# A change to a kernel

A Trainium2 kernel in raw Bass. Each change is traced through the code before it is run; then its result is given, and at the end why.

## The inputs

From the reference program:

~~~python
kernel_name = 'mk_seq_preln_d4_jaxref_r8_d32b67'
~~~

The reference program's inputs, by name, type and shape:

~~~text
L0_attn_hidden_states: float32 [2, 1024, 128]
L0_attn_w_attn: float32 [128, 384]
L0_attn_b_attn: float32 [384]
L0_attn_w_proj: float32 [128, 128]
L0_attn_b_proj: float32 [128]
L0_ffn_w_gate: int32 [384, 128]
L0_ffn_w_up: int32 [384, 128]
L0_ffn_w_down: int32 [128, 384]
L1_attn_Wq: float32 [128, 128]
L1_attn_bq: float32 [128]
L1_attn_Wk: float32 [128, 128]
L1_attn_bk: float32 [128]
L1_attn_Wv: float32 [128, 128]
L1_attn_bv: float32 [128]
L1_ffn_base_W: float32 [128, 128]
L1_ffn_base_b: float32 [128]
L1_ffn_shared_A: float32 [16, 128]
L1_ffn_shared_B: float32 [128, 16]
L1_ffn_routed_A: float32 [6, 16, 128]
L1_ffn_routed_B: float32 [6, 128, 16]
L1_ffn_router_W: float32 [6, 128]
L1_ffn_router_b: float32 [6]
L2_attn_Wq: float32 [128, 128]
L2_attn_bq: float32 [128]
L2_attn_Wk: float32 [128, 128]
L2_attn_bk: float32 [128]
L2_attn_Wv: float32 [128, 128]
L2_attn_bv: float32 [128]
L2_attn_Wo: float32 [128, 128]
L2_attn_bo: float32 [128]
L2_ffn_gate_w: float32 [128, 8]
L2_ffn_w1: float32 [8, 128, 256]
L2_ffn_b1: float32 [8, 256]
L2_ffn_w2: float32 [8, 256, 128]
L2_ffn_b2: float32 [8, 128]
L2_ffn_ln_g: float32 [8, 128]
L2_ffn_ln_b: float32 [8, 128]
L3_attn_W_qkv: float32 [128, 3072]
L3_attn_RF: float32 [16, 64, 64]
L3_attn_W_out: float32 [1024, 128]
L3_attn_b_out: float32 [128]
L3_ffn_gate_w: float32 [8, 128]
L3_ffn_w1: float32 [8, 512, 128]
L3_ffn_w2: float32 [8, 128, 512]
L3_ffn_w3: float32 [8, 512, 128]
~~~

## The kernel

This version passes the check below. Parts that the changes do not touch are left out, as marked.

~~~python
import collections
import itertools
from contextlib import ExitStack
import numpy as np
import concourse.bass as bass
from concourse import mybir
F32 = mybir.dt.float32
BF16 = mybir.dt.bfloat16
F32R = mybir.dt.float32r
I32 = mybir.dt.int32
ALU = mybir.AluOpType
ACT = mybir.ActivationFunctionType
AX = mybir.AxisListType
P = 128
B, S, D = 2, 1024, 128
T = B * S
NT = T // P
CH = 512
NC = T // CH
TPC = CH // P
# ... lines 21 to 28 stand in the diff
        self.nc, self.m, self.k, self.before, self.biased, self.counted = nc, m, k, before, biased, counted
# ... lines 30 to 36 stand in the diff
        return NC * self.biased + c + 1
    def split_xnT(self):
        self.split = tuple(self.m.rounded.take(name, [P, T], F32R) for name in ("x_high", "x_low"))
        self.m.splits += 1
        return self.split
    def split_value(self, c):
        return NC * self.splits_before + c + 1
    def loads(self, n):
        area = self.k % 2
        self.m.loads[area] += n
        return self.m.loaded[area], 16 * self.m.loads[area]
    def done(self, c):
        return NC * self.counted + c + 1
    def after(self, dve, c):
        self.statistics(dve, c)
        if c and self.early:
            self.normalise(dve, c - 1)
    def vector(self, dve):
        while self.counted_stats < NC:
            self.statistics(dve, self.counted_stats)
        while self.counted_xn < NC:
            self.normalise(dve, self.counted_xn)
    def statistics(self, dve, c):
        nc, m = self.nc, self.m
        assert c == self.counted_stats
        self.counted_stats += 1
        dve.wait_ge(*self.before.ready[c])
        for t in range(c * TPC, (c + 1) * TPC):
            last = nc.vector.bn_stats(m.stats[:, t, :], m.x[:, t, :])
        last.then_inc(m.ln_var, 1)
        dve.wait_ge(m.ln_var, 2 * self.value(c) - 1)
        for t in range(c * TPC, (c + 1) * TPC):
            last = nc.vector.bn_aggr(m.meanvar[:, t, :], m.stats[:, t, :])
        last.then_inc(m.ln_var, 1)
    def normalise(self, dve, c):
        nc, m = self.nc, self.m
        self.counted_xn += 1
        dve.wait_ge(m.ln_rstd, 2 * self.value(c))
        for t in range(c * TPC, (c + 1) * TPC):
            last = nc.vector.tensor_scalar(m.xn[:, t, :], m.x[:, t, :], m.meanvar[:, t, 0:1],
                                           m.rstd[:, t:t + 1], ALU.subtract, ALU.mult)
        last.then_inc(m.ln_xn, 1)
    def gpsimd(self, pool, bias):
# ... lines 80 to 91 stand in the diff
                high, low = self.split
                pool.wait_ge(m.x_high_set, self.split_value(c))
# ... lines 94 to 99 stand in the diff
            pool.wait_ge(m.consts_in, 16 * (2 + len(BIASES)))
        xs = m.x[:, c * TPC:(c + 1) * TPC, :]
        pool.wait_ge(m.ln_xn, self.value(c))
# ... lines 103 to 113 stand in the diff
            if n >= len(self.banks):
                pe.wait_ge(m.ln_xnT, self.value(n - len(self.banks)))
            for j in range(TPC):
                last = nc.tensor.transpose(m.ps[:, self.banks[n % len(self.banks)], j * P:(j + 1) * P], m.xn[:, n * TPC + j, :], m.ident[:, :])
            last.then_inc(m.ln_turned, 1)
            self.turned += 1
        pe.wait_ge(m.ln_xnT, self.value(c))
        if self.split:
            pe.wait_ge(m.x_low_set, self.split_value(c))
    def copy_xnT(self, act, c):
        nc, m = self.nc, self.m
        while self.copied < min(c + 1, NC):
            n = self.copied
            act.wait_ge(m.ln_turned, self.value(n))
            nc.scalar.activation(m.xnT[:, n * CH:(n + 1) * CH], m.ps[:, self.banks[n % len(self.banks)], :], ACT.Copy).then_inc(m.ln_xnT, 1)
            if self.split:
                act.wait_ge(m.ln_xnT, self.value(n))
                nc.scalar.activation(self.split[0][:, n * CH:(n + 1) * CH], m.xnT[:, n * CH:(n + 1) * CH], ACT.Copy).then_inc(m.x_high_set, 1)
            self.copied += 1
def l0_attn(nc, m, A, sem, sb, norm):
    H, HD, PAD, GH = 16, 8, 32, 4
    G = H // GH
    UNITS = B * G
    TB = S // P
# ... lines 138 to 155 left out
    before = sb("l0a_before", [P, 2, P], BF16)
# ... lines 157 to 193 left out
    def probs(g):
        i = g % RING
        return m.xnT[:, :].rearrange("p (h n) -> p h n", h=GH) if i == 0 else ring[:, i - 1, :, :]
# ... lines 197 to 205 left out
    def pieces_at():
        at = {}
        for u in range(1, UNITS):
# ... lines 209 to 212 left out
            for h, t in zip(range(first, end), span):
                gone += t
                while n < NP and (spent + cost[n] / 2) * sum(span) <= gone * sum(cost):
# ... lines 216 to 218 left out
            assert n == NP
# ... lines 220 to 261 left out
    BANK, FREED, EXPS = {}, {}, {}
# ... lines 263 to 288 left out
    def sync(sp):
# ... lines 290 to 295 left out
        sp.dma_start(before[:, :, :], A["L0_attn_before"]).then_inc(w_in, 16)
# ... lines 297 to 344 left out
    def gpsimd(pool):
        pool.wait_ge(w_in, w_all)
        nc.gpsimd.tensor_scalar(logw[:, :], weight[:, :], 1e-30, None, ALU.max).then_inc(log_steps, 1)
        pool.wait_ge(log_steps, 2)
        nc.gpsimd.tensor_scalar(logw[:, :], logw[:, :], 1 / SCALE, None, ALU.mult).then_inc(log_steps, 1)
        nc.gpsimd.tensor_scalar(masked[:, :], weight[:, :], 0.0, -1e30, ALU.is_le, ALU.mult).then_inc(log_steps, 1)
        pool.wait_ge(log_steps, 4)
        nc.gpsimd.tensor_tensor(logw[:, :], logw[:, :], masked[:, :], ALU.add).then_inc(log_steps, 1)
        pool.wait_ge(log_steps, 6)
        nc.gpsimd.tensor_tensor(log_low, logw[:, :], log_high.bitcast(F32), ALU.subtract).then_inc(log_steps, 1)
        for u in range(UNITS):
            for n in range(NG):
                for p in range(2):
                    if u * HALVES + 2 * n + p in BY_POOL:
                        weigh(pool, u, n, p)
    def tensor(pe):
        pe.wait_ge(w_in, w_all)
        for c in range(NC):
            norm.wait_xnT(pe, c)
            for j in range(2):
# ... lines 365 to 367 left out
                nc.tensor.matmul(m.ps[:, n % 4, :], w[:, j, :], m.xnT[:, c * CH:(c + 1) * CH], start=True, stop=True).then_inc(p_mm, 1)
            if c:
                pe.wait_ge(v_set, c)
            for t in range(c * TPC, (c + 1) * TPC):
                mm = nc.tensor.matmul(m.ps[:, 4, t % TPC * P:(t % TPC + 1) * P], m.xnT[:, t * P:(t + 1) * P], w[:, 2, :], start=True, stop=True)
# ... lines 373 to 380 left out
        def scores_by_query(u, n):
# ... lines 382 to 388 left out
            if kind == "diagonal":
                for e in range(2):
                    nc.tensor.matmul(m.ps[:, bank + e, :], identb[:, :], before[:, 0, :].unsqueeze(1).broadcast_to([P, TPC, P]),
                                     start=True, stop=False, skip_group_check=True)
                for i in range(TPC):
                    b = slice((at * TPC + i) * P, (at * TPC + i + 1) * P)
                    for e in range(2):
                        rows = slice(HALF * e, HALF * e + STACKED)
                        mm = nc.tensor.matmul(m.ps[:, bank + e, i * P:(i + 1) * P], qs[rows, u % BUFS, pair, b], ks[rows, u % BUFS, pair, b],
                                              start=False, stop=True, skip_group_check=True)
            else:
                wd = piece_width(n)
                for e in range(2):
                    rows = slice(HALF * e, HALF * e + STACKED)
# ... lines 403 to 411 left out
        def scores_by_key(u, at):
# ... lines 413 to 421 left out
            for e in range(2):
                rows = slice(HALF * e, HALF * e + LONG)
# ... lines 424 to 434 left out
            if with_mask:
                for e in range(2):
                    nc.tensor.matmul(m.ps[:, BANK[h, e], wd - P:wd], identb[:, :], before[:, 1, :], start=False, stop=True,
# ... lines 438 to 477 left out
    def scalar(act):
        def high(n):
            cs = slice(n // 2 % 2 * CH, (n // 2 % 2 + 1) * CH)
# ... lines 481 to 484 left out
            nc.scalar.activation(parts[:, 0, n % 2, cs], m.ps[:, n % 4, :], ACT.Identity, bias=bqk[:, n % 2:n % 2 + 1]).then_inc(high_set, 1)
        def mid(n):
            cs = slice(n // 2 % 2 * CH, (n // 2 % 2 + 1) * CH)
# ... lines 488 to 530 left out
    def vector(dve, after):
        def left_of_high(n):
            c = n // 2
            cs = slice(c % 2 * CH, (c % 2 + 1) * CH)
# ... lines 535 to 540 left out
        for n in range(2 * NC):
            c = n // 2
            cs = slice(c % 2 * CH, (c % 2 + 1) * CH)
# ... lines 544 to 554 left out
        dve.wait_ge(m.ln_xnT, norm.value(NC - 1))
        nc.vector.memset(m.ps[:, 7, :], 0.0).then_inc(cleared, 1)
        def maximum(u, n):
# ... lines 558 to 560 left out
            heads = slice(2 * pair, 2 * pair + 2)
# ... lines 562 to 584 left out
        def divide(u, qc):
# ... lines 586 to 588 left out
            turned = m.ps[:, BANK["turn_num", u, qc], :].rearrange("p (t h e) -> p t h e", h=GH, e=PAD)
            r = rec[:, k % 2, :].rearrange("p (t h) -> p t h", h=GH)
            nc.vector.reciprocal(r, turned[:, :, :, HD]).then_inc(rec_set, 1)
            dve.wait_ge(rec_set, k + 1)
            t0 = b * TB + qc * TPC
            nc.vector.tensor_tensor(o[:, t0:t0 + TPC, g * GH * HD:(g + 1) * GH * HD].rearrange("p t (h e) -> p t h e", e=HD),
                                    turned[:, :, :, 0:HD], r.unsqueeze(3).broadcast_to([P, TPC, GH, HD]), ALU.mult).then_inc(o_set, 1)
# ... lines 596 to 612 left out
    return Part([(x_done, norm.done(c)) for c in range(NC)], tensor=tensor, vector=vector, scalar=scalar, gpsimd=gpsimd, sync=sync,
                before_norm={"gpsimd": set_ones}, bias="L0_attn_b_proj")
def l0_ffn(nc, m, A, sem, sb, norm):
# ... lines 616 to 636 left out
    def tensor(pe):
        def gates(c):
            norm.wait_xnT(pe, c)
            cs = slice(c * CH, (c + 1) * CH)
# ... lines 641 to 683 left out
    return Part([(x_done, norm.done(c)) for c in range(NC)], tensor=tensor, vector=vector, scalar=scalar, sync=sync,
                before_norm={"scalar": widen})
def l1_attn(nc, m, A, sem, sb, norm):
# ... lines 687 to 695 left out
    bias = sb("l1a_bias", [P, 5, D])
# ... lines 697 to 708 left out
    def sync(sp):
# ... lines 710 to 714 left out
        sp.dma_start(bias[:, 0, :], A["L1_attn_bkv"][0:1, :].broadcast_to([P, D])).then_inc(w_in, 16)
        sp.dma_start(bias[:, 1, :], A["L1_attn_bkv"][1:2, :].broadcast_to([P, D])).then_inc(w_in, 16)
        sp.dma_start(bias[:, 4, :], A["L1_attn_bkv"][1:2, :].broadcast_to([P, D])).then_inc(w_in, 16)
# ... lines 718 to 729 left out
    def take_rotated(act):
        act.wait_ge(rot_mm, 1)
        nc.scalar.activation(w[:, 2:4, :].rearrange("p a b -> p (a b)"), m.ps[:, 0, 0:2 * P], ACT.Copy)
        nc.scalar.activation(bias[:, 2:4, :].rearrange("p a b -> p (a b)"), m.ps[:, 0, 2 * P:4 * P], ACT.Copy).then_inc(rot_set, 1)
    def tensor(pe):
        pe.wait_ge(rot_set, 1)
        for n, t in enumerate(ORDER):
# ... lines 737 to 741 left out
            nc.tensor.matmul(m.ps[:, n % 4, 0:width], m.xnT[:, t * P:(t + 1) * P], cols, start=True, stop=True).then_inc(mm_done, 1)
    def scalar(act):
        norm.copy_xnT(act, NC - 1)
        for half in range(2):
            act.wait_ge(step, STEPS * half + 4)
            nc.scalar.activation(ex[:, :, :], sc[:, :, :], ACT.Exp, scale=SCALE).then_inc(exps, 1)
    STEPS = 11
    def vector(dve, after):
        count = [0]
        def then(ins):
            ins.then_inc(step, 1)
            count[0] += 1
            dve.wait_ge(step, count[0])
        for n, t in enumerate(ORDER):
            dve.wait_ge(mm_done, n + 1)
            dst, k, b0 = (kv0[:, t, :, :], 2, 0) if t < HB else (qkv1[:, t - HB, :, :], 3, 2)
            nc.vector.tensor_tensor(dst, m.ps[:, n % 4, 0:k * D].rearrange("p (a d) -> p a d", d=D), bias[:, b0:b0 + k, :],
                                    ALU.add).then_inc(taken, 1)
        for half in range(2):
            dve.wait_ge(taken, 8 * half + 8)
            hs = slice(half * TPC, (half + 1) * TPC)
# ... lines 763 to 787 left out
            assert count[0] == STEPS * (half + 1)
        after(dve, 2)
        after(dve, 3)
    return Part([(x_done, 1), (x_done, 2), (step, STEPS), (step, 2 * STEPS)], tensor=tensor, vector=vector, scalar=scalar, sync=sync,
                before_norm={"vector": widen, "tensor": rotate, "scalar": take_rotated})
def l1_ffn(nc, m, A, sem, sb, norm):
    E, R = 6, 16
# ... lines 795 to 809 left out
    h_set, turned, hT_set = sem("l1f_h_set"), sem("l1f_turned"), sem("l1f_hT_set")
# ... lines 811 to 815 left out
    def tensor(pe):
        pe.wait_ge(w_in, w_all)
        for c in range(NC):
            norm.wait_xnT(pe, c)
            for j in range(TPC):
                t = c * TPC + j
                mm = nc.tensor.matmul(m.ps[:, c, j * W:(j + 1) * W], m.xnT[:, t * P:(t + 1) * P], wa[:, :], start=True, stop=True)
            mm.then_inc(h_mm, 1)
        norm.wait_xnT(pe, NC - 1)
        for c in range(NC + 1):
            if c < NC:
# ... lines 827 to 831 left out
                mm.then_inc(turned, 1)
            if c:
# ... lines 834 to 837 left out
                for j in range(TPC):
                    t = b * TPC + j
                    y = m.ps[:, 6 + b % 2, j * P:(j + 1) * P]
                    nc.tensor.matmul(y, m.xnT[:, t * P:(t + 1) * P], base[:, :], start=(j == 0), stop=False, skip_group_check=True)
                    mm = nc.tensor.matmul(y, hT[:, b % 2, j * P:(j + 1) * P], wb[:, :], start=False, stop=True, skip_group_check=True)
                mm.then_inc(y_mm, 1)
    def scalar(act):
# ... lines 845 to 847 left out
        for c in range(NC):
            act.wait_ge(turned, c + 1)
# ... lines 850 to 853 left out
    def vector(dve, after):
        count = [0]
        def then(ins):
            ins.then_inc(step, 1)
            count[0] += 1
            dve.wait_ge(step, count[0])
        L = r.logits
        then(nc.vector.memset(L[:, :, E:EP], -3e38))
        dve.wait_ge(w_in, w_all)
        hview = lambda c: m.ps[:, c, 0:TPC * W].rearrange("p (j w) -> p j w", w=W)
        for c in range(NC):
            dve.wait_ge(h_mm, c + 1)
            ts = slice(c * TPC, (c + 1) * TPC)
            nc.vector.tensor_copy(h[:, ts, E * R:HID], hview(c)[:, :, E * R:HID])
            ins = nc.vector.tensor_tensor(L[:, ts, 0:E], hview(c)[:, :, HID:W], rb[:, :].unsqueeze(1).broadcast_to([P, TPC, E]), ALU.add)
# ... lines 869 to 872 left out
        then(nc.vector.tensor_tensor(e_[:, :, :], L[:, :, :], bc(r.first[:, :]), ALU.subtract))
        then(nc.vector.tensor_tensor(sel_[:, :, :], r.is_first[:, :, :], r.is_second[:, :, :], ALU.add))
        assert STEP_D <= count[0], count[0]
# ... lines 876 to 884 left out
        for c in range(NC):
            ts = slice(c * TPC, (c + 1) * TPC)
# ... lines 887 to 898 left out
    return Part([(x_done, norm.done(c)) for c in range(NC)], tensor=tensor, vector=vector, scalar=scalar, sync=sync, bias="L1_ffn_base_b")
def l2_attn(nc, m, A, sem, sb, norm):
    H, HD = 16, 8
    G = H // 4
    PAD = 32
    TB = S // P
# ... lines 905 to 910 left out
    hmask = sb("l2a_hmask", [P, H])
    own = sb("l2a_own", [P, 4])
    early = sb("l2a_early", [P, NT * D])
    low, expd = (early[:, n * 2 * CH:(n + 1) * 2 * CH].rearrange("p (a b) -> p a b", a=2) for n in range(2))
    pos = sb("l2a_pos", [P, 2, CH])
    phi = sb("l2a_phi", [P, 2, T])
    ktok = sb("l2a_ktok", [P, NT, D])
    vpad = sb("l2a_vpad", [P, NT, H, PAD])
    qm = sb("l2a_qm", [P, 2, 4, P])
    at = sb("l2a_at", [P, 2, G, 4 * P])
    state = sb("l2a_state", [P, 2, H, PAD])
    numT = sb("l2a_numT", [P, 2, G * P])
    den, rec = sb("l2a_den", [P, 2, H]), sb("l2a_rec", [P, 2, H])
# ... lines 924 to 929 stand in the diff
    v_mm, v_set, k_turned, ktok_set = (sem(f"l2a_{n}") for n in ("v_mm", "v_set", "k_turned", "ktok_set"))
    qm_set, a_mm, a_set, s_mm, s_set = (sem(f"l2a_{n}") for n in ("qm_set", "a_mm", "a_set", "s_mm", "s_set"))
    n_mm, n_out, n_turned, den_set, rec_set, o_set = (sem(f"l2a_{n}") for n in ("n_mm", "n_out", "n_turned", "den_set", "rec_set", "o_set"))
    o_turned, oT_set, y_mm = (sem(f"l2a_{n}") for n in ("o_turned", "oT_set", "y_mm"))
    x_done = m.x_done
    def sync(sp):
        sp.dma_start(w[:, :, :], A["L2_attn_w"]).then_inc(w_in, 16)
        sp.dma_start(wo[:, :], A["L2_attn_wo"]).then_inc(w_in, 16)
        sp.dma_start(bqk[:, :], A["L2_attn_bqk"]).then_inc(w_in, 16)
        sp.dma_start(bv[:, :], A["L2_attn_bv"].broadcast_to([P, D])).then_inc(w_in, 16)
        sp.dma_start(causal[:, :], A["causal"]).then_inc(w_in, 16)
        sp.dma_start(hmask[:, :], A["hmask"]).then_inc(w_in, 16)
    def clear(pool):
        pool.wait_ge(w_in, w_all)
        nc.gpsimd.memset(vpad[:, :, :, :], 0.0).then_inc(zeroed, 1)
        nc.gpsimd.memset(state[:, :, :, :], 0.0).then_inc(zeroed, 1)
        pool.wait_ge(zeroed, 2)
        nc.gpsimd.memset(vpad[:, :, :, HD:VW], 1.0).then_inc(zeroed, 1)
    def gpsimd(pool):
        pool.wait_ge(own_set, 1)
        for t in range(NT):
            c = t // TPC
            pool.wait_ge(phi_set, 2 * c + 1)
            if t >= 2:
                pool.wait_ge(a_mm, G * (t - 1))
            nc.gpsimd.tensor_tensor(qm[:, t % 2, :, :], phi[:, 0, t * P:(t + 1) * P].unsqueeze(1).broadcast_to([P, 4, P]),
                                    own[:, :].unsqueeze(2).broadcast_to([P, 4, P]), ALU.mult).then_inc(qm_set, 1)
            if 1 <= t <= NC:
                norm.add_bias(pool, m.bias_of["L2_attn_bo"], t - 1)
    def tensor(pe):
        pe.wait_ge(w_in, w_all)
        for c in range(NC):
            norm.wait_xnT(pe, c)
            cs = slice(c * CH, (c + 1) * CH)
            for j in range(2):
                n = 2 * c + j
                if n >= 4:
                    pe.wait_ge(phi_set, n - 3)
                nc.tensor.matmul(m.ps[:, n % 4, :], w[:, j, :], m.xnT[:, cs], start=True, stop=True).then_inc(p_mm, 1)
            if c:
                pe.wait_ge(v_set, c)
            for t in range(c * TPC, (c + 1) * TPC):
                mm = nc.tensor.matmul(m.ps[:, 4, t % TPC * P:(t % TPC + 1) * P], m.xnT[:, t * P:(t + 1) * P], w[:, 2, :], start=True, stop=True)
            mm.then_inc(v_mm, 1)
        for c in range(NC):
# ... lines 975 to 983 left out
        def scores(t):
            pe.wait_ge(qm_set, t + 1)
            for g in range(G):
                if t:
                    pe.wait_ge(a_set, G * (t - 1) + g + 1)
                rows = slice(PAD * g, PAD * (g + 1))
# ... lines 990 to 1040 left out
    def scalar(act):
        for n in range(2 * NC):
# ... lines 1043 to 1047 left out
            nc.scalar.activation(pos[:, n % 2, :], m.ps[:, n % 4, :], ACT.Relu, bias=bqk[:, n % 2:n % 2 + 1]).then_inc(expd_set, 1)
# ... lines 1049 to 1062 left out
    def vector(dve, after):
# ... lines 1064 to 1071 left out
        for n in range(2 * NC):
            if n + 1 < 2 * NC:
                lower(n + 1)
            if n % 2:
# ... lines 1076 to 1078 left out
                ts = slice(c * TPC, (c + 1) * TPC)
                nc.vector.tensor_tensor(vpad[:, ts, :, 0:HD], m.ps[:, 4, :].rearrange("p (t h e) -> p t h e", h=H, e=HD),
# ... lines 1081 to 1099 left out
        def divide(t):
            dve.wait_ge(n_turned, t + 1)
            turned = m.ps[:, 5, :].rearrange("p (h e) -> p h e", e=PAD)
            nc.vector.tensor_scalar(den[:, t % 2, :], turned[:, :, HD], 1e-6, None, ALU.add).then_inc(den_set, 1)
# ... lines 1104 to 1106 left out
            nc.vector.tensor_tensor(o[:, t, :].rearrange("p (h e) -> p h e", e=HD), turned[:, :, 0:HD],
                                    rec[:, t % 2, :].unsqueeze(2).broadcast_to([P, H, HD]), ALU.mult).then_inc(o_set, 1)
        def add(c):
            dve.wait_ge(y_mm, c + 1)
            dve.wait_ge(m.biased, norm.biased_value(c))
            xs = m.x[:, c * TPC:(c + 1) * TPC, :]
            nc.vector.tensor_tensor(xs, m.ps[:, 6, :].rearrange("p (j d) -> p j d", d=D), xs, ALU.add).then_inc(x_done, 1)
            after(dve, c)
        for t in range(NT + 2):
            if t < NT:
                mask_scores(t)
            if t < NT:
                mask_state(t)
            if t >= 2:
                divide(t - 2)
            if t >= TPC + 3 and (t - 3) % TPC == 0:
# ... lines 1123 to 1135 stand in the diff
    w1_high, w1_low = (m.rounded.take(f"l2f_w1_{n}", [P, 2, F], F32R) for n in ("high", "low"))
    w2c = sb("l2f_w2c", [P, 2, FT, D])
    w2_mean = sb("l2f_w2_mean", [P, 2, FT])
    b1 = sb("l2f_b1", [P, E, FT])
    gate = sb("l2f_gate", [P, E])
    lnb = sb("l2f_lnb", [E, D])
    lng = sb("l2f_lng", [P, E, D])
    b2, b2_high, b2_low = (sb(f"l2f_b2{n}", [2 * E, D]) for n in ("", "_high", "_low"))
    b2_rows = m.rounded.take("l2f_b2_rows", [P, D], F32R)
    b2_mean, is_high, is_low = (sb(f"l2f_{n}", [2 * E, 1]) for n in ("b2_mean", "is_high", "is_low"))
    pick = m.rounded.take("l2f_pick", [P, E, P], F32R)
    hT = sb("l2f_hT", [P, 2, FT, CH])
    z = sb("l2f_z", [P, 3, TPC, D])
    square = sb("l2f_square", [P, TPC, D])
# ... lines 1150 to 1158 left out
    wte_set, turned, wteT_set, lnb_mm, lnb_added = (sem(f"l2f_{n}") for n in ("wte_set", "turned", "wteT_set", "lnb_mm", "lnb_added"))
# ... lines 1160 to 1162 left out
    def sync(sp):
        sp.dma_start(gate[:, :], A["L2_ffn_gate_w"]).then_inc(small_in, 16)
# ... lines 1165 to 1175 left out
    def tensor(pe):
        pe.wait_ge(small_in, small_all)
        for t in range(NT):
            if t % TPC == 0:
                norm.wait_xnT(pe, t // TPC)
            mm = nc.tensor.matmul(m.ps[:, 5, t * E:(t + 1) * E], m.xnT[:, t * P:(t + 1) * P], gate[:, :], start=True, stop=True)
        mm.then_inc(logits, 1)
        def up(n):
            e, c = divmod(n, NC)
            cs = slice(c * CH, (c + 1) * CH)
# ... lines 1186 to 1189 left out
            for f in range(FT):
                fs = slice(f * P, (f + 1) * P)
# ... lines 1192 to 1212 left out
        def turn_weights():
            pe.wait_ge(wte_set, 1)
            for c in range(NC):
# ... lines 1216 to 1219 left out
                mm.then_inc(turned, 1)
# ... lines 1221 to 1229 left out
        for n in range(STEPS):
# ... lines 1231 to 1237 left out
        down(STEPS - 1)
    def scalar(act):
# ... lines 1240 to 1256 left out
        def turn(c):
            act.wait_ge(turned, c + 1)
            nc.scalar.activation(wteT[:, c * CH:(c + 1) * CH], m.ps[0:E, 6 + c % 2, :], ACT.Copy).then_inc(wteT_set, 1)
        for n in range(STEPS):
            e, c = divmod(n, NC)
            for f in range(FT):
                act.wait_ge(up_done, FT * n + f + 1)
                if n >= 2:
                    act.wait_ge(o_done, n - 1)
                nc.scalar.activation(hT[:, n % 2, f, :], m.ps[:, 2 * (n % 2) + f, :], ACT.Gelu, bias=b1[:, e, f:f + 1]).then_inc(h_done, 1)
            if n == 1:
                act.wait_ge(step, 2 + RANK_STEPS)
                nc.scalar.activation(gap[:, :], gap[:, :], ACT.Exp).then_inc(exps, 1)
            if n == 4:
                for k in range(NC):
                    turn(k)
            if c == 0 and e + 1 < E:
                round_weights(e + 1)
# ... lines 1275 to 1281 stand in the diff
                pool.wait_ge(up_done, FT * NC * (e - 1))
            nc.gpsimd.tensor_tensor(w1_low[:, e % 2, :], w[:, e % 2, W1:W1 + F], w1_high[:, e % 2, :].bitcast(F32), ALU.subtract).then_inc(w1_low_set, 1)
            pool.wait_ge(w2_summed, 2 * e + 2)
            if e >= 2:
                pool.wait_ge(o_done, NC * (e - 1))
            for f in range(FT):
                ins = nc.gpsimd.tensor_scalar(w2c[:, e % 2, f, :], w[:, e % 2, W2 + f * D:W2 + (f + 1) * D], w2_mean[:, e % 2, f:f + 1], None, ALU.subtract)
            ins.then_inc(w2_centred, 1)
        split_weights(0)
        for n in range(STEPS):
            e, c = divmod(n, NC)
            if c == 0 and e + 1 < E:
                split_weights(e + 1)
            if n >= 4:
                pool.wait_ge(y_set, n - 3)
            pool.wait_ge(squared, n + 1)
            nc.gpsimd.tensor_scalar(ve[:, n % 4, :], ss[:, n % 4, :], 1.0 / D, EPS, ALU.mult, ALU.add).then_inc(scales, 1)
            pool.wait_ge(scales, 3 * n + 1)
            nc.gpsimd.tensor_tensor(rs[:, n % 4, :], ve[:, n % 4, :], m.power[:, 0:TPC], ALU.pow).then_inc(scales, 1)
            pool.wait_ge(scales, 3 * n + 2)
# ... lines 1302 to 1307 stand in the diff
            ins.then_inc(step, 1)
            count[0] += 1
            dve.wait_ge(step, count[0])
        def sum_weights(e):
            dve.wait_ge(w_in[e % 2], 16 * (e // 2 + 1))
            if e >= 2:
                dve.wait_ge(w2_centred, e - 1)
            nc.vector.tensor_reduce(w2_mean[:, e % 2, :], w[:, e % 2, W2:W2 + F].rearrange("p (f d) -> p f d", d=D), AX.X, ALU.add).then_inc(w2_summed, 1)
            dve.wait_ge(w2_summed, 2 * e + 1)
            nc.vector.tensor_scalar(w2_mean[:, e % 2, :], w2_mean[:, e % 2, :], 1.0 / D, None, ALU.mult).then_inc(w2_summed, 1)
        def bias_rows():
            dve.wait_ge(small_in, small_all)
            I = m.ident
# ... lines 1321 to 1340 left out
        L = r.logits
        dve.wait_ge(logits, 1)
        then(nc.vector.tensor_copy(L[:, :, :].rearrange("p t e -> p (t e)"), m.ps[:, 5, 0:NT * E]))
# ... lines 1344 to 1346 left out
        assert count[0] == 2 + RANK_STEPS
# ... lines 1348 to 1378 left out
        for n in range(STEPS):
# ... lines 1380 to 1382 left out
                weights()
            if n >= 2:
                add(n - 2)
                if n - 2 >= STEPS - NC:
                    after(dve, n - 2 - (STEPS - NC))
            if n == 5:
                dve.wait_ge(y_done, n - 1)
                for k in range(NC):
                    add_biases(k)
                dve.wait_ge(lnb_added, NC)
            if c == 0 and e + 1 < E:
                sum_weights(e + 1)
        for n in (STEPS - 2, STEPS - 1):
# ... lines 1396 to 1402 stand in the diff
    TB = S // P
    SW = D + 1
    sb("rounded", [P, ROUNDED])
    m.rounded.fresh()
    x_high, x_low = norm.split_xnT()
    wrf_high, wrf_low = (m.rounded.take(n, [P, 2 * RT, P], F32R) for n in ("wrf_high", "wrf_low"))
    wqk = sb("l3a_wqk", [P, 2 * RT, D])
    rf = sb("l3a_rf", [P, RT, P])
    wv = sb("l3a_wv", [P, RT, P])
    wout = sb("l3a_wout", [P, RT, D])
    rows = sb("l3a_rows", [P, 2])
    sel = m.rounded.take("l3a_sel", [P, RT, P], F32R)
    rn = m.rounded.take("l3a_rn", [P, 2, CH], F32R)
# ... lines 1416 to 1426 left out
    norm.banks = (7,)
# ... lines 1428 to 1454 left out
    def before_norm(pe):
# ... lines 1456 to 1613 left out
    def vector(dve, after):
# ... lines 1615 to 1621 left out
        def reciprocals(c, step):
# ... lines 1623 to 1626 left out
            elif step <= 4:
# ... lines 1628 to 1631 left out
            elif step == 5:
# ... lines 1633 to 1635 left out
            elif step == 6:
# ... lines 1637 to 1662 left out
    return Part([(x_done, norm.done(c)) for c in range(NC)], tensor=tensor, vector=vector, scalar=scalar_main, sync=sync,
                before_norm={"tensor": before_norm, "scalar": scalar, "vector": low_products}, bias="L3_attn_b_out")
def l3_ffn(nc, m, w_dram, gate_dram, sem, sb, sb_late, norm):
    E, F = 8, 512
# ... lines 1667 to 1675 left out
    gate = sb("l3f_gate", [P, E])
# ... lines 1677 to 1718 left out
    turned, xgT_set, up_done, sg_done, h_done, down_done, y_set = (m.again() for _ in range(7))
    back_in = [m.again() for _ in range(NC)]
    y_done = sem("l3f_y_done")
    def sync(sp):
        sp.dma_start(gate[:, :], gate_dram).then_inc(gate_in, 16)
# ... lines 1724 to 1726 left out
        for c in range(NC):
            sp.wait_ge(m.ln_xn, norm.value(c))
# ... lines 1729 to 1738 left out
        for c in range(NC):
            for half in range(2):
                ts = slice(half * NT + c * TPC, half * NT + (c + 1) * TPC)
                sp.dma_start(back[:, ts, :], rows[:, ts, :]).then_inc(back_in[c].sem, 16)
# ... lines 1743 to 1754 left out
    def gpsimd(pool):
        def gather(s):
            if s >= RING:
                pool.wait_ge(*turned(s - RING + 1))
            nc.gpsimd.indirect_dma_start(xg[:, s % RING, :], None, m.token_rows, bass.IndirectOffsetOnAxis(ap=token_i[:, s:s + 1], axis=0),
                                         ).then_inc(gathered[s % RING], 16)
        constants(pool)
        pool.wait_ge(*rows_out(16 * NC))
        pool.wait_ge(*listed(1))
        for s in range(RING):
            gather(s)
        pool.wait_ge(*listed(2))
        for s in range(TILES):
            if s + RING < TILES:
                gather(s + RING)
            pool.wait_ge(*y_set(s + 1))
            nc.gpsimd.indirect_dma_start(m.expert_rows, bass.IndirectOffsetOnAxis(ap=target_i[:, s:s + 1], axis=0), y[:, s % RING, :], None,
                                         ).then_inc(scattered[s % RING], 16)
    def tensor(pe):
        pe.wait_ge(gate_in, gate_all)
        for t in range(NT):
            if t % TPC == 0:
                norm.wait_xnT(pe, t // TPC)
            last = nc.tensor.matmul(m.ps[:, 5, t * E:(t + 1) * E], m.xnT[:, t * P:(t + 1) * P], gate[:, :], start=True, stop=True)
        last.then_inc(logits.sem, 1)
        pe.wait_ge(*consts_set(8))
        pe.wait_ge(*marked(3))
        nc.tensor.matmul(m.ps[:, 3, 0:E], ones[:, :], chosen_sum[:, :], start=True, stop=True).then_inc(counted.sem, 1)
        ranks = m.ps[:, 4, 0:NX * E]
        nc.tensor.matmul(ranks, earlier[:, :], chosen[:, :, :].rearrange("p t e -> p (t e)"), start=True, stop=False, skip_group_check=True)
        for t in range(NX - 1):
            mm = nc.tensor.matmul(ranks[:, (t + 1) * E:NX * E], ones[:, :], chosen[:, t, :].unsqueeze(1).broadcast_to([P, NX - 1 - t, E]),
                                  start=False, stop=(t == NX - 2), skip_group_check=True)
        mm.then_inc(counted.sem, 1)
        for t in range(NX):
            pe.wait_ge(*found(t // TB + 1))
            mm = nc.tensor.matmul(m.ps[:, 2, 0:2 * TILES], at_place[:, t, :], source[:, t, :, :].rearrange("p n s -> p (n s)"),
                                  start=(t == 0), stop=(t == NX - 1))
        mm.then_inc(mapped.sem, 1)
        def turn(s):
# ... lines 1795 to 1797 left out
            nc.tensor.transpose(m.ps[:, 6 + s % 2, 0:P], xg[:, s % RING, :], m.ident[:, :]).then_inc(turned.sem, 1)
# ... lines 1799 to 1841 left out
                act.wait_ge(*shifted(1))
                nc.scalar.activation(e1[:, :, :], d1[:, :, :], ACT.Exp, scale=-1.0).then_inc(exps.sem, 1)
                act.wait_ge(*shifted(2))
                nc.scalar.activation(e2[:, :, :], d2[:, :, :], ACT.Exp, scale=-1.0).then_inc(exps.sem, 1)
            act.wait_ge(*down_done(s + 1))
            if s >= RING:
                act.wait_ge(scattered[s % RING], 16 * (s // RING))
            nc.scalar.activation(y[:, s % RING, :], m.ps[:, 4 + s % 2, 0:D], ACT.Copy).then_inc(y_set.sem, 1)
    TB = NX // 4
    def vector(dve, after):
        n = [0]
        def then(ins):
            ins.then_inc(step, 1)
            n[0] += 1
            dve.wait_ge(step, n[0])
        dve.wait_ge(*logits(1))
        L = r.logits
        then(nc.vector.tensor_copy(L[:, :, :].rearrange("p t e -> p (t e)"), m.ps[:, 5, 0:NT * E]))
        bc = lambda a: a.unsqueeze(2).broadcast_to([P, NT, E])
        def distances():
            nc.vector.tensor_tensor(d1[:, :, :], bc(r.first[:, :]), L[:, :, :], ALU.subtract).then_inc(shifted.sem, 1)
            then(nc.vector.tensor_tensor(d2[:, :, :], bc(r.second[:, :]), L[:, :, :], ALU.subtract))
            nc.vector.tensor_scalar(d2[:, :, :], d2[:, :, :], 0.0, None, ALU.max).then_inc(shifted.sem, 1)
        def masks():
            then(nc.vector.scalar_tensor_tensor(out=fac[:, :, :], in0=L[:, :, :], scalar=-1.0, in1=L[:, :, :], op0=ALU.mult, op1=ALU.max))
            then(nc.vector.tensor_tensor(keep1[:, :, :], fac[:, :, :], bc(r.first[:, :]), ALU.max))
            then(nc.vector.tensor_tensor(keep2[:, :, :], fac[:, :, :], bc(r.second[:, :]), ALU.max))
            dve.wait_ge(*shifted(2))
            then(nc.vector.scalar_tensor_tensor(out=keep1[:, :, :], in0=keep1[:, :, :], scalar=0.02, in1=d1[:, :, :], op0=ALU.mult, op1=ALU.is_ge))
            then(nc.vector.scalar_tensor_tensor(out=keep2[:, :, :], in0=keep2[:, :, :], scalar=0.02, in1=d2[:, :, :], op0=ALU.mult, op1=ALU.is_ge))
            then(nc.vector.tensor_tensor(keep2[:, :, :], keep2[:, :, :], r.is_first[:, :, :], ALU.is_gt))
        def weights():
            dve.wait_ge(*exps(2))
            then(nc.vector.tensor_tensor(keep1[:, :, :], keep1[:, :, :], e1[:, :, :], ALU.mult))
            then(nc.vector.tensor_tensor(keep2[:, :, :], keep2[:, :, :], e2[:, :, :], ALU.mult))
# ... lines 1877 to 1880 left out
        def places():
# ... lines 1882 to 1912 left out
            for q in range(4):
                ts = slice(q * TB, (q + 1) * TB)
                nc.vector.tensor_tensor(at_place[:, ts, :], place[:, ts].unsqueeze(2).broadcast_to([P, TB, P]),
# ... lines 1916 to 1938 left out
        def copy_turned(s):
            dve.wait_ge(*turned(s + 1))
# ... lines 1941 to 1981 left out
def largest(nc, then, m, r, E, values, value, chosen):
    bc = lambda a: a[:, :].unsqueeze(2).broadcast_to([P, NT, E])
    early_wins = m.descending[:, 0:E].unsqueeze(1).broadcast_to([P, NT, E])
    then(nc.vector.tensor_reduce(value[:, :], values[:, :, :], AX.X, ALU.max))
    then(nc.vector.tensor_tensor(r.tmp[:, :, :], values[:, :, :], bc(value), ALU.is_equal))
# ... lines 1987 to 1991 left out
    then(nc.vector.scalar_tensor_tensor(out=r.rest[:, :, :], in0=r.is_first[:, :, :], scalar=-3e38, in1=r.logits[:, :, :], op0=ALU.mult, op1=ALU.add))
# ... lines 1993 to 1997 left out
BIASES = ["L0_attn_b_proj", "L1_ffn_base_b", "L2_attn_bo", "L3_attn_b_out"]
# ... lines 1999 to 2007 left out
class Arena:
# ... lines 2009 to 2013 left out
    def take(self, name, shape, dt=F32):
        size = {F32: 4, F32R: 4, I32: 4, BF16: 2}[dt]
        words = (int(np.prod(shape[1:])) * size + 31) // 32 * 8
        assert self.used + words <= self.area.shape[1], (name, self.used, words)
# ... lines 2018 to 2024 left out
def program(nc, A, out, parts):
    with ExitStack() as ctx:
# ... lines 2027 to 2031 left out
        m.ps = ctx.enter_context(nc.psum_tensor("ps", [P, 8, 512], F32))
# ... lines 2033 to 2037 left out
        m.xnT = sb("xnT", [P, T])
# ... lines 2039 to 2041 left out
        m.meanvar = sb("meanvar", [P, NT, 2])
        m.vareps = sb("vareps", [P, NT])
        m.rstd = sb("rstd", [P, NT])
        m.power = sb("power", [P, NT])
        m.bias = sb("bias", [P, len(BIASES), D])
        m.consts_in, m.x_in, m.set_up, m.out_written = sem("consts_in"), [sem(f"x_in{c}") for c in range(NC)], sem("set_up"), sem("out_written")
        m.ln_var, m.ln_rstd = sem("ln_var"), sem("ln_rstd")
# ... lines 2049 to 2056 left out
        m.bias_of = {name: m.bias[:, n, :] for n, name in enumerate(BIASES)}
# ... lines 2058 to 2063 left out
        for k, name in enumerate(parts):
            sb = arenas[k % 2].fresh()
            norm = Norm(nc, m, k, built[-1][1] if built else start, sum(p.bias is not None for _, p in built),
                        sum(p.ready[0][0] is m.x_done for _, p in built))
# ... lines 2068 to 2071 left out
            if name == "l1_attn":
                part = l1_attn(nc, m, A, sem, sb, norm)
            if name == "l1_ffn":
                part = l1_ffn(nc, m, A, sem, sb, norm)
            if name == "l2_attn":
                part = l2_attn(nc, m, A, sem, sb, norm)
            if name == "l2_ffn":
                part = l2_ffn(nc, m, A, sem, sb, norm)
            if name == "l3_attn":
                part = l3_attn(nc, m, A, sem, sb, norm)
            if name == "l3_ffn":
                late = arenas[0].fresh()
                late("rounded", [P, ROUNDED])
                part = l3_ffn(nc, m, A["L3_ffn_w"], A["L3_ffn_gate_w"], sem, sb, late, norm)
# ... lines 2086 to 2091 stand in the diff
        @block.sync
        def _(sp):
            x_view = A["x"].rearrange("(t p) d -> p t d", p=P)
            for c in range(NC):
                sp.dma_start(m.x[:, c * TPC:(c + 1) * TPC, :], x_view[:, c * TPC:(c + 1) * TPC, :]).then_inc(m.x_in[c], 16)
            sp.dma_start(m.ident[:, :], A["ident"]).then_inc(m.consts_in, 16)
            sp.dma_start(m.descending[:, :], A["descending"]).then_inc(m.consts_in, 16)
            for n, name in enumerate(BIASES):
                m_bias = m.bias[:, n, :]
                sp.dma_start(m_bias, A[name].broadcast_to([P, D])).then_inc(m.consts_in, 16)
            for k, (norm, part) in enumerate(built):
                if k >= 2:
                    for c in range(NC):
                        sp.wait_ge(*built[k - 2][1].ready[c])
# ... lines 2106 to 2108 left out
            for c in range(NC):
                sp.wait_ge(*last.ready[c])
# ... lines 2111 to 2113 left out
        def _(pe):
            for norm, part in built:
                if "tensor" in part.before_norm:
                    part.before_norm["tensor"](pe)
# ... lines 2118 to 2120 left out
        def _(dve):
            for norm, part in built:
                if "vector" in part.before_norm:
                    part.before_norm["vector"](dve)
                norm.vector(dve)
                part.vector(dve, after(norm))
        @block.scalar
        def _(act):
            for norm, part in built:
                if "scalar" in part.before_norm:
                    part.before_norm["scalar"](act)
                part.scalar(act)
        @block.gpsimd
        def _(pool):
            nc.gpsimd.memset(m.xn1[:, :, D:D + 1], 1.0).then_inc(m.set_up, 1)
            nc.gpsimd.memset(m.power[:, :], -0.5).then_inc(m.set_up, 1)
            for norm, part in built:
# ... lines 2138 to 2144 stand in the diff
    c = np.ascontiguousarray
    f = {}
    f["x"] = c(a["L0_attn_hidden_states"]).reshape(T, D)
    f["ident"] = np.eye(P, dtype=np.float32)
    f["descending"] = c(np.broadcast_to(np.arange(8, 0, -1, dtype=np.float32), (P, 8)))
    up = lambda w: np.asarray(w).transpose(0, 2, 1)
    down = lambda w: np.asarray(w).transpose(0, 2, 1).reshape(w.shape[0], -1, P, D).transpose(0, 2, 1, 3).reshape(w.shape[0], P, -1)
    f["L3_ffn_w"] = c(np.concatenate([up(a["L3_ffn_w1"]), up(a["L3_ffn_w3"]), down(a["L3_ffn_w2"])], axis=2))
    f["L3_ffn_gate_w"] = c(np.asarray(a["L3_ffn_gate_w"]).T)
    w = np.asarray(a["L0_attn_w_attn"])
    mix = lambda a: a.reshape(*a.shape[:-1], 16, 8).swapaxes(-1, -2).reshape(a.shape)
    w = w.reshape(D, 3, D)
    f["L0_attn_w"] = c(np.concatenate([mix(w[:, :2]), w[:, 2:]], axis=1))
# ... lines 2158 to 2164 left out
    before = np.where(np.tril(np.ones((P, P)), -1) > 0, -1e30, 0)
    f["L0_attn_before"] = c(np.stack([before, before.T], axis=1)).astype(bf16)
# ... lines 2167 to 2175 left out
    theta = (np.float32(1) / (np.power(np.float32(10000.0), np.arange(0, 8, 2, dtype=np.float32)) / np.float32(8))).astype(np.float32)
# ... lines 2177 to 2218 left out
    for name in BIASES:
# ... lines 2220 to 2232 left out
~~~

## The check

Each version is built for the chip and then run in the instruction-level simulator with its race detector on. The run must end, and the outputs must be finite and agree with the reference within bounds. A version can fail by a data race, a semaphore race, a deadlock, NaN or inf, wrong values, a read of memory that it has not written, or a refusal by the build. The simulator fills memory that was never written with NaN and refuses most reads of bytes that still belong to an earlier tile. The race detector takes semaphore waits and drains, with what follows from them, as order. Queue order serves between TensorE's matmuls and transposes, except in the row-tile case below; on another engine it does not order a compute instruction's write after an earlier compute instruction's read, whatever the distance. It also counts as data races, when nothing orders them, two engines on one PSUM bank and 32-partition quadrant, reads included; two matmuls from different row tiles of one tiling mode into one bank and quadrant; and two Pool instructions in which different Q7 cores both read or both write the same 16 partitions, the cores being counted from each operand's start partition. A wait on an engine's compute instruction covers its earlier compute instructions. Most reads of SBUF or PSUM bytes last written under another tensor's name are refused, padding included.

## Change 1, to the kernel above

~~~diff
--- before.py
+++ after.py
@@ -21,8 +21,8 @@
 LN_EPS = 1e-5
 class Part:
     def __init__(self, ready, tensor=None, vector=None, scalar=None, gpsimd=None, sync=None,
-                 before_norm=None, bias=None, early=True):
-        self.ready, self.before_norm, self.bias, self.early = ready, before_norm or {}, bias, early
+                 before_norm=None, bias=None, early=True, roots=False):
+        self.ready, self.before_norm, self.bias, self.early, self.roots = ready, before_norm or {}, bias, early, roots
         self.tensor, self.vector, self.scalar, self.gpsimd, self.sync = tensor, vector, scalar, gpsimd, sync
 class Norm:
     def __init__(self, nc, m, k, before, biased, counted):
@@ -30,7 +30,7 @@
         self.early = before.early
         self.banks, self.bias_late = (6, 7), False
         self.split, self.splits_before = None, m.splits
-        self.counted_stats = self.counted_xn = self.turned = self.copied = 0
+        self.counted_stats = self.counted_roots = self.counted_xn = self.turned = self.copied = 0
     def value(self, c):
         return NC * self.k + c + 1
     def biased_value(self, c):
@@ -80,12 +80,8 @@
         nc, m = self.nc, self.m
         if self.k == 0:
             pool.wait_ge(m.set_up, 2)
-        for c in range(NC):
-            ts = slice(c * TPC, (c + 1) * TPC)
-            pool.wait_ge(m.ln_var, 2 * self.value(c))
-            nc.gpsimd.tensor_scalar(m.vareps[:, ts], m.meanvar[:, ts, 1], LN_EPS, None, ALU.add).then_inc(m.ln_rstd, 1)
-            pool.wait_ge(m.ln_rstd, 2 * self.value(c) - 1)
-            nc.gpsimd.tensor_tensor(m.rstd[:, ts], m.vareps[:, ts], m.power[:, ts], ALU.pow).then_inc(m.ln_rstd, 1)
+        while self.counted_roots < NC:
+            self.root(pool, self.counted_roots)
         for c in range(NC):
             if self.split:
                 cs = slice(c * CH, (c + 1) * CH)
@@ -94,6 +90,15 @@
                 nc.gpsimd.tensor_tensor(low[:, cs], m.xnT[:, cs], high[:, cs].bitcast(F32), ALU.subtract).then_inc(m.x_low_set, 1)
             if bias is not None and not self.bias_late:
                 self.add_bias(pool, bias, c)
+    def root(self, pool, c):
+        nc, m = self.nc, self.m
+        assert c == self.counted_roots
+        self.counted_roots += 1
+        ts = slice(c * TPC, (c + 1) * TPC)
+        pool.wait_ge(m.ln_var, 2 * self.value(c))
+        nc.gpsimd.tensor_scalar(m.vareps[:, ts], m.meanvar[:, ts, 1], LN_EPS, None, ALU.add).then_inc(m.ln_rstd, 1)
+        pool.wait_ge(m.ln_rstd, 2 * self.value(c) - 1)
+        nc.gpsimd.tensor_tensor(m.rstd[:, ts], m.vareps[:, ts], m.power[:, ts], ALU.pow).then_inc(m.ln_rstd, 1)
     def add_bias(self, pool, bias, c):
         nc, m = self.nc, self.m
         if c == 0 and self.k == 0:
@@ -103,11 +108,9 @@
         nc.gpsimd.tensor_tensor(xs, xs, bias.unsqueeze(1).broadcast_to([P, TPC, D]), ALU.add).then_inc(m.biased, 1)
     def wait_xnT(self, pe, c):
         nc, m = self.nc, self.m
-        if self.turned == 0:
-            pe.wait_ge(*self.before.ready[NC - 1])
-            if self.k == 0:
-                pe.wait_ge(m.set_up, 2)
-                pe.wait_ge(m.consts_in, 16 * (2 + len(BIASES)))
+        if self.turned == 0 and self.k == 0:
+            pe.wait_ge(m.set_up, 2)
+            pe.wait_ge(m.consts_in, 16 * (2 + len(BIASES)))
         while self.turned < min(c + 2, NC):
             n = self.turned
             pe.wait_ge(m.ln_xn, self.value(n))
@@ -924,6 +927,7 @@
     o = early.rearrange("p (t d) -> p t d", d=D)
     oT = sb("l2a_oT", [P, CH])
     norm.bias_late = True
+    norm.banks = (5, 6)
     w_in, w_all = norm.loads(6)
     zeroed, own_set = sem("l2a_zeroed"), sem("l2a_own_set")
     p_mm, lowered, expd_set, elu_set, phi_set = (sem(f"l2a_{n}") for n in ("p_mm", "lowered", "expd_set", "elu_set", "phi_set"))
@@ -1123,13 +1127,14 @@
                 add((t - 3) // TPC - 1)
         add(NC - 1)
     return Part([(x_done, norm.done(c)) for c in range(NC)], tensor=tensor, vector=vector, scalar=scalar, gpsimd=gpsimd, sync=sync,
-                before_norm={"gpsimd": clear}, bias="L2_attn_bo", early=False)
+                before_norm={"gpsimd": clear}, bias="L2_attn_bo")
 def l2_ffn(nc, m, A, sem, sb, norm):
     E, F = 8, 256
     FT = F // P
     W1, W2, B1 = 0, F, 2 * F
     EPS = 1e-6
     STEPS = E * NC
+    norm.banks = (7, 3)
     m.rounded.fresh()
     x_high, x_low = norm.split_xnT()
     w = sb("l2f_w", [P, 2, 2 * F])
@@ -1275,7 +1280,7 @@
             if n:
                 squares(n - 1)
         squares(STEPS - 1)
-    def gpsimd(pool):
+    def gpsimd(pool, root):
         def split_weights(e):
             pool.wait_ge(w1_high_set, e + 1)
             if e >= 2:
@@ -1302,6 +1307,8 @@
             if n == 0:
                 pool.wait_ge(wte_set, 1)
             nc.gpsimd.tensor_tensor(wrs[:, n % 4, :], rs[:, n % 4, :], wte[:, c * TPC:(c + 1) * TPC, e], ALU.mult).then_inc(scales, 1)
+            if n > STEPS - NC + 1:
+                root(pool, n - (STEPS - NC + 2))
     def vector(dve, after):
         count = [0]
         def then(ins):
@@ -1396,7 +1403,7 @@
             add(n)
             after(dve, n - (STEPS - NC))
     return Part([(y_done, STEPS - NC + c + 1) for c in range(NC)], tensor=tensor, vector=vector, scalar=scalar, gpsimd=gpsimd, sync=sync,
-                early=False)
+                early=False, roots=True)
 def l3_attn(nc, m, A, sem, sb, norm):
     HEADS, DH, R = 16, 64, 64
     RT = HEADS * R // P
@@ -2086,6 +2093,8 @@
             built.append((norm, part))
         last = built[-1][1]
         following = {id(a): b for (a, _), (b, _) in zip(built, built[1:])}
+        def root(norm):
+            return following[id(norm)].root if id(norm) in following else lambda pool, c: None
         def after(norm):
             return following[id(norm)].after if id(norm) in following else lambda dve, c: None
         block = ctx.enter_context(nc.Block())
@@ -2138,7 +2147,9 @@
                 if "gpsimd" in part.before_norm:
                     part.before_norm["gpsimd"](pool)
                 norm.gpsimd(pool, m.bias_of.get(part.bias))
-                if part.gpsimd:
+                if part.gpsimd and part.roots:
+                    part.gpsimd(pool, root(norm))
+                elif part.gpsimd:
                     part.gpsimd(pool)
 ALL_PARTS = ["l0_attn", "l0_ffn", "l1_attn", "l1_ffn", "l2_attn", "l2_ffn", "l3_attn", "l3_ffn"]
 def layouts(a):
~~~

### Trace

1. The hunks, in order.
- `Part` gains `roots=False`.
- `Norm` gains `counted_roots`.
- `Norm.gpsimd`: the inline loop on `m.ln_var` / `m.ln_rstd` becomes `while self.counted_roots < NC: self.root(...)`.
- `root` is new and holds the same two Pool instructions for one chunk, on `m.vareps` and `m.rstd`.
- `wait_xnT`: the PE wait on `self.before.ready[NC - 1]` goes. The `k == 0` waits stay.
- `l2_attn`: `norm.banks = (5, 6)`; its `Part` loses `early=False`.
- `l2_ffn`: `norm.banks = (7, 3)`; its `gpsimd` takes `root` and calls it for n > STEPS - NC + 1; its `Part` gets `early=False` replaced by `roots=True`.
- `program`: a `root(norm)` lookup, and the Pool block passes it when `part.roots`.

2. `root` itself. The instructions match the removed ones: `tensor_scalar` on `meanvar[:, ts, 1]`, then `pow`, both SBUF on Pool. For chunk c the waits are `ln_var >= 2 * value(c)` and `ln_rstd >= 2 * value(c) - 1`. Each root adds 2 to `ln_rstd`, so chunk c ends at 2 * value(c). The assert keeps the order, and `while` skips chunks already done. Names and numbers agree.

3. `l2_ffn` Pool calls. STEPS = 8 * 4 = 32. The test `n > 29` holds for n = 30 and 31, giving `root(0)` and `root(1)`. Chunks 2 and 3 are done in the next `norm.gpsimd`. On DVE, n = 30 runs `add(28)` and `after(dve, 0)`; n = 31 runs `add(29)` and `after(dve, 1)`, which waits for root 0. Pool reaches root 0 after its step 30 scales, which need `squared >= 31` and `y_set >= 27`. The lines that feed step 30 on DVE (1380 to 1382) and the squares are partly left out. The placement in step 30 looks matched to the DVE order, but it is not fully closed by printed lines. After the loop, `add(30)` with `after(dve, 2)` normalises chunk 1 and `add(31)` with `after(dve, 3)` normalises chunk 2. Chunk 2's root comes once Pool leaves the part, and Pool's last work, step 31, has `y_set >= 28`. No printed line of Pool's step 31 waits on those adds.

4. The removed PE wait, for `l2_attn` after `l1_ffn`. `l1_ffn` writes y into banks 6 + b % 2. Chunk 0 turns into bank 5 after `ln_xn >= value(0)`. Chunk 1 turns into bank 6. Does DVE still read bank 6 for b = 2? `normalise(1)` is issued from `after(dve, 2)`, after `add` of chunk 2 and after statistics that wait on its `x_done`, so `ln_xn` at value(1) covers that read. With banks (6, 7) chunk 1 would have met bank 7, still to be read for b = 3; the new pair avoids that. Bank 5's previous users are in left-out lines.

5. The same wait for `l2_ffn` with banks (7, 3). The printed `l2_attn` lines place `turned` in bank 5 and y in bank 6. Banks 7 and 3 are off those two; their users in the recurrent part are left out. `xnT` is overwritten by ScalarE after `ln_turned`, whose transpose follows all earlier PE reads of `xnT`. The skill page "TensorE: Matmul & The Clock Gate" states that matmuls start and complete in program order, so that overwrite is ordered.

6. Now `early=True` on `l2_attn`. `self.early = before.early`, so the norm of `l2_ffn` now has `early` true. The DVE loop of `l2_attn` runs t = 0..17. `add` is called at t = 7 (c = 0), t = 11 (c = 1), t = 15 (c = 2), and once after the loop (c = 3). At t = 7, `after(dve, 0)` does statistics only. At t = 11, `after(dve, 1)` does `statistics(1)`, then `normalise(dve, 0)`, which begins `dve.wait_ge(m.ln_rstd, 2 * self.value(0))`.

7. Who increments `ln_rstd` for that value? Only `root(pool, 0)` of the `l2_ffn` norm. `l2_attn` has `roots` false, so its Pool function gets no `root` and calls none. Pool reaches root 0 only in `norm.gpsimd` of the next part, after the whole `l2_attn` `gpsimd` loop, t = 0..15. Can Pool complete that loop while DVE stands at t = 11?

8. Pool's trip t waits `a_mm >= G * (t - 1)` with G = 16 // 4 = 4.
- t = 14: `a_mm >= 52`, that is scores 0..12 issued and complete.
- t = 15: `a_mm >= 56`, that is scores 0..13.
PE's `scores(t)` waits for group g on `a_set >= G * (t - 1) + g + 1`.
- scores(12): 45 to 48.
- scores(13): 49 to 52.
DVE at t = 11 has run `mask_scores(0)` to `mask_scores(11)`. The body of `mask_scores` is left out, but the count G * (t - 1) + g + 1 fits G increments per masked tile, so `a_set` stands at 48.

9. Closing the cycle with these numbers:
- DVE at t = 11 waits for root 0 from Pool.
- Pool at t = 15 waits for `a_mm` 56. Trip 14 gets its 52, since scores(12) needs only 48.
- PE at scores(13), g = 0, waits for `a_set` 49.
- `a_set` 49 comes from `mask_scores(12)`, which DVE issues on its next trip, after the wait it is held at.
One trip is missing, and no timing changes it: every wait is a counted one, and each queue issues in its own order. Could ScalarE supply `a_set` instead? The mask step is a function called in the DVE loop (`mask_scores(t)`), and no printed ScalarE line increments `a_set`; lines 1049 to 1062 are left out.

10. Does the old code escape? With `early=False`, `after(dve, 1)` did statistics only, and DVE went on to t = 12 and beyond. Chunk 0 was normalised in `norm.vector`, after the whole part. Earlier parts that stay early have little or no Pool work behind DVE's late steps: `l1_ffn` and `l1_attn` have no `gpsimd` at all. `l0_attn` does have Pool work, but its setting is unchanged. `l2_attn` is the one part whose Pool loop is interleaved with DVE to the end and which gets no root calls.

11. Weighing. The cyclic wait in `l2_attn` holds on every schedule, with `mask_scores` incrementing `a_set` on DVE as an unprinted link. A bank conflict from the removed PE wait, for example `l0_ffn` turning into banks 6 and 7 after `l0_attn`, is possible but rests on left-out bank tables. The expected outcome is that DVE, Pool and PE wait on one another at DVE trip 11 of `l2_attn`, and the run does not end.

Verdict before the run: it deadlocks (chance of passing: 8 in 100).

### Result

The version deadlocked.

~~~text
DeadlockException: Deadlock detected!
simulate(): machine quiescent with 37 timeline(s) still parked — deadlock:
  core 0 I-10126: parked on SemWait { wait: SyncWait { sync_type: semaphore, id: 108, ant_name: Some("ln_rstd"), wait_mode: sem_ge_imm, wait_value: Some(42), wait_reg: None }, receive_overhead_ns: 7 }
  core 0 I-12633: parked on SemWait { wait: SyncWait { sync_type: semaphore, id: 191, ant_name: Some("l2a_n_mm"), wait_mode: sem_ge_imm, wait_value: Some(13), wait_reg: None }, receive_overhead_ns: 4 }
  core 0 I-13926: parked on SemWait { wait: SyncWait { sync_type: semaphore, id: 187, ant_name: Some("l2a_a_mm"), wait_mode: sem_ge_imm, wait_value: Some(56), wait_reg: None }, receive_overhead_ns: 35 }
[cut]
~~~

## Trying a fix

Steps 7 to 9 found this fault. `ln_rstd` 42 is `2 * value(0)` for `l2_ffn`'s norm (k = 5), the DVE wait; `l2a_a_mm` 56 is Pool's trip 15. The list is cut before PE. Pool must supply root 0 between trips 14 and 15.

~~~diff
--- before.py
+++ after.py
@@ -950,5 +950,5 @@
         pool.wait_ge(zeroed, 2)
         nc.gpsimd.memset(vpad[:, :, :, HD:VW], 1.0).then_inc(zeroed, 1)
-    def gpsimd(pool):
+    def gpsimd(pool, root):
         pool.wait_ge(own_set, 1)
         for t in range(NT):
@@ -961,4 +961,6 @@
             if 1 <= t <= NC:
                 norm.add_bias(pool, m.bias_of["L2_attn_bo"], t - 1)
+            if t == NT - 2:
+                root(pool, 0)
     def tensor(pe):
         pe.wait_ge(w_in, w_all)
@@ -1128,5 +1130,5 @@
         add(NC - 1)
     return Part([(x_done, norm.done(c)) for c in range(NC)], tensor=tensor, vector=vector, scalar=scalar, gpsimd=gpsimd, sync=sync,
-                before_norm={"gpsimd": clear}, bias="L2_attn_bo")
+                before_norm={"gpsimd": clear}, bias="L2_attn_bo", roots=True)
 def l2_ffn(nc, m, A, sem, sb, norm):
     E, F = 8, 256
~~~

Pool passed trip 14 in the failed run, and DVE reached its wait after `statistics(0)`, so root 0 can run there and release DVE. Root 1 is first needed at DVE trip 15, after `mask_scores(15)`, when Pool can finish its loop and enter the next `norm.gpsimd`. Later roots follow in order. The remaining risk is a bank race in `l2_ffn` or `l3_attn` from the removed PE wait, since left-out lines hold some bank users. Chance of passing: 77 in 100.

The patched version failed with a data race.

~~~text
PsumBankConflict: PSUM bank conflict (core 0): PE WRITE(ps) and the earlier DVE READ(ps) both use PSUM bank 5, partitions 0-31, and nothing orders them: the earlier instruction is DVE instruction #1255 and engine PE is only synchronized with DVE instructions through #1254. Two engines may not access one 2048-byte PSUM bank within the same 32-partition quadrant at the same time, reads included and whether or not their bytes overlap (here partitions 0-127 on DVE and 0-127 on PE): the bank is one single-ported RAM per partition and the hardware does not arbitrate. On trn2 the NEFF runs to completion and NRT reports TRAINIUM_NC_ERROR_TYPE_PSUM_COLLISION (NRT_EXEC_COMPLETED_WITH_ERR, code 1004), a colliding read can return corrupted data and a colliding Activation or DVE write is mostly dropped; measured for every pairing of a PE write, an Activation read or write and a DVE read or write in one block, clean across quadrants and across banks. Order the two with a semaphore wait, or put them on different banks. (neuron-cc's scheduler fences such pairs, in a pass concourse does not run; Tile
~~~

### A second try, on top of the first

The first fault is gone: the deadlock no longer shows, and a race that it hid does. DVE #1255 reads bank 5 while PE, ordered only through #1254, writes it. Neither number names a part, and the text is cut. Change 1 removed PE's wait on `before.ready[NC - 1]` from `wait_xnT`. The first call waits only for chunks 0 and 1; `normalise(1)` is issued in `after(dve, 2)`, before the last `add`. That add's PSUM read is therefore uncovered when PE's first matmuls of the next part follow. Likely this is `l2_ffn` into `l3_attn`, or `l3_attn` into the gate matmuls of `l3_ffn` in bank 5. This repair holds those matmuls. The two L3 parts, whose banks were not re-chosen, wait before their transposes; the others keep early transposes.

~~~diff
--- before.py
+++ after.py
@@ -29,5 +29,5 @@
         self.nc, self.m, self.k, self.before, self.biased, self.counted = nc, m, k, before, biased, counted
         self.early = before.early
-        self.banks, self.bias_late = (6, 7), False
+        self.banks, self.bias_late, self.turn_late = (6, 7), False, False
         self.split, self.splits_before = None, m.splits
         self.counted_stats = self.counted_roots = self.counted_xn = self.turned = self.copied = 0
@@ -109,5 +109,8 @@
     def wait_xnT(self, pe, c):
         nc, m = self.nc, self.m
-        if self.turned == 0 and self.k == 0:
+        first = self.turned == 0
+        if first and self.turn_late:
+            pe.wait_ge(*self.before.ready[NC - 1])
+        if first and self.k == 0:
             pe.wait_ge(m.set_up, 2)
             pe.wait_ge(m.consts_in, 16 * (2 + len(BIASES)))
@@ -121,4 +124,6 @@
             last.then_inc(m.ln_turned, 1)
             self.turned += 1
+        if first and not self.turn_late:
+            pe.wait_ge(*self.before.ready[NC - 1])
         pe.wait_ge(m.ln_xnT, self.value(c))
         if self.split:
@@ -1435,4 +1440,5 @@
     recip, high, rest = (phik[:, n // 2, n % 2 * CH:(n % 2 + 1) * CH] for n in range(3))
     norm.banks = (7,)
+    norm.turn_late = True
     w_in, w_all = norm.loads(8)
     prod = sem("l3a_prod")
@@ -1684,4 +1690,5 @@
     w_down = sb("l3f_w_down", [P, E, F])
     gate = sb("l3f_gate", [P, E])
+    norm.turn_late = True
     count_i = sb("l3f_count_i", [P, P], I32)
     count = sb("l3f_count", [P, P])
~~~

The wait covers every chunk's last add before any part's first matmul on the normalised input, so bank 5 is ordered. It waits for the last `add` of the preceding part, whose PE work is already queued; that `add` can also stand on DVE behind roots of the next norm on Pool, but these wait for no PE work behind this wait, so it adds no cycle. Early transposes remain up to `l2_ffn`; their banks raised nothing in the earlier parts. What remains is PE work in `before_norm`, which stood ahead of this wait in the old code too, and a possible third fault in left-out L3 lines. Chance of passing: 82 in 100.

The patched version passed the check.

The run confirms the two patches together; no hunk ran alone, and the version was not run on a chip. It cures both faults but adds more order than needed. Of the two places that the second try named, the first, `l2_ffn` into `l3_attn`, is wrong: `l2_ffn` keeps `early=False`, so that hold was unneeded. "Between trips 14 and 15" is too narrow: root 0 needs only DVE trip 7's statistics. Early transposes in `l3_ffn` are given up.

## Why change 1 failed

A counted wait must not depend on work queued behind it; this comes from the code. The norm after `l2_attn` had its roots queued on Pool after the whole `l2_attn` loop. `early=False` protected the old kernel, because DVE then asked for no root until its own loop was over.

The second fault has another rule: a semaphore wait covers a PSUM read only if an increment that it counts is made by that read or by work ordered after it. Printed lines exclude `l2_ffn` into `l3_attn`, whose `early=False` puts every normalisation after the last `add`. What remains is likely `l3_attn` into the gate matmuls of `l3_ffn`; the bank that the last `add` of `l3_attn` reads is in left-out lines. The PE wait on `self.before.ready[NC - 1]`, which change 1 removed, had ordered that read.

A chip would hang on the first fault too (not run): the skill's page on debugging hangs names unsatisfiable semaphore waits as a usual cause.

The trace in hindsight. The forecast was right, and steps 6 to 9 decided it. The printed diff shows steps 1 and 3 wrong on one point, which does not touch the forecast. Step 1 says that `l2_ffn` gets `early=False` replaced by `roots=True`, but the diff keeps it: `early=False, roots=True`. So in the norm after `l2_ffn`, `after` does statistics only, and step 3's claims that `after(dve, 1)` waits for root 0 and that the later calls normalise chunks 1 and 2 are false.

Steps 8 and 9 rested on the left-out body of `mask_scores`. The `a_mm` count in the message agrees with theirs, but the printed message does not show the `a_set` wait. Step 10's "the one part whose Pool loop is interleaved with DVE to the end" is unsupported, because `l0_attn` has a Pool loop too and `BY_POOL` is not printed.

Step 11 was right that the removed PE wait could bring a bank conflict. The first repaired run met one, though not shown to be at its example, `l0_ffn` after `l0_attn`. The patched version still turns early there and keeps the `l2_ffn` roots of step 3; the simulator found no fault in either.

To carry over. When a flag lets one engine start the next stage's work early, find which queue produces each value that work waits for, and check that the producer is issued before anything that depends on the waiting engine's later trips. When a wait is removed with it, check each later access that the wait had ordered.
